# A change to a kernel

A Trainium2 kernel in raw Bass. Each change is traced through the code before it is run; then its result is given, and at the end why.

## The inputs

From the reference program:

~~~python
kernel_name = 'mk_seq_postln_d2_jaxref_r8_37ae21'
~~~

The reference program's inputs, by name, type and shape:

~~~text
L0_attn_x: float32 [4, 1024, 128]
L0_attn_t: float32 [512, 128]
L0_ffn_w_shared_in: float32 [128, 256]
L0_ffn_w_shared_out: float32 [128, 128]
L0_ffn_w1_shared: float32 [128, 256]
L0_ffn_w2: float32 [8, 128, 128]
L0_ffn_w_gate: float32 [128, 8]
L0_ffn_gate_bias: float32 [8]
L1_attn_phazor: float32 [128, 2]
L1_attn_phazor_init: float32 [128, 2]
L1_attn_last_conv_re: float32 [128]
L1_attn_last_conv_im: float32 [128]
L1_ffn_w_shared_in: float32 [128, 256]
L1_ffn_w_shared_out: float32 [128, 128]
L1_ffn_w1_shared: float32 [128, 256]
L1_ffn_w2: float32 [8, 128, 128]
L1_ffn_w_gate: float32 [128, 8]
L1_ffn_gate_bias: float32 [8]
~~~

## The kernel

This version passes the check below. Parts that the changes do not touch are left out, as marked.

~~~python
import numpy as np
import concourse.bass as bass
from concourse import mybir
from contextlib import ExitStack
F32 = mybir.dt.float32
BF16 = mybir.dt.bfloat16
ALU = mybir.AluOpType
ACT = mybir.ActivationFunctionType
AX = mybir.AxisListType
ADD, SUB, MUL = ALU.add, ALU.subtract, ALU.mult
P = 128
BATCH, TIME = 4, 1024
# ... lines 13 to 16 left out
GROUP = 512
TILES = GROUP // P
EXPERTS = 8
EPS = 1e-5
FFT = 1536
BLOCKS = 6
ORDER = [1, 5, 3, 2, 4, 0]
ROOT = float(np.sqrt(3.0) / 2)
HEADS = EXPERTS // 2
UNITS = 2 + 4 * TILES
SCALAR_PAIRS = (0, 1, 2, 3)
# ... lines 28 to 36 left out
VECTOR_OPS = vector_pair(TILES)
SCALAR_OPS = 2 * HEADS * len(SCALAR_PAIRS)
def forward_matrices():
    m = np.zeros((BLOCKS, 4, P, P))
# ... lines 41 to 52 left out
def inverse_matrices():
    m = np.zeros((BLOCKS, 4, P, P))
# ... lines 55 to 78 left out
def build(nc, d, out):
    ctx = ExitStack()
    with ctx:
# ... lines 82 to 88 left out
        u = [[conv[:, 2 * k + i, :] for i in range(2)] for k in range(BLOCKS)]
        z = u
        work = [conv[:, 12 + n, :] for n in range(16)]
        spec = [[conv[:, 28 + 2 * k + i, :] for i in range(2)] for k in range(BLOCKS)]
        prod = [[conv[:, 40 + 4 * r + i, :] for i in range(4)] for r in range(2)]
        late = [conv[:, 4 * n:4 * n + 4, :].rearrange("p a c -> p (a c)") for n in range(3)]
        fwd = sb("fwd", [P, BLOCKS, 4, P])
        inv = sb("inv", [P, BLOCKS, 4, P])
        filt = sb("filt", [P, 20, P])
        t_in = filt[:, 0:TAPS // P]
        t_u = filt[:, 4:16].rearrange("p (k i) c -> p k i c", k=BLOCKS)
# ... lines 100 to 102 left out
        t_spec = sb("t_spec", [P, BLOCKS, 2, P])
# ... lines 104 to 114 left out
        x1T = sb("x1T", [P, 2, GROUP])
# ... lines 116 to 119 left out
        part = sb("part", [P, 2, HEADS, 2, P])
# ... lines 121 to 131 left out
        SM = [[sb(f"sm{i}_{g}", [P, TILES, 2]) for g in range(2)] for i in range(2)]
# ... lines 133 to 140 left out
        phazor, phazor_init, last = sb("phazor", [P, 2]), sb("phazor_init", [P, 2]), sb("last", [P, 2])
# ... lines 142 to 151 left out
        def hidden_ps(unit, odd):
            if unit % 2 == 0:
                return ps[6], ps[7]
            first = (2 * odd + 2 * (unit == 1)) % 4
            return o_ps[first], o_ps[first + 1]
# ... lines 157 to 166 left out
        products, spectra, z_block, z_kept = sem("products"), sem("spectra"), sem("z_block"), sem("z_kept")
        dve_inv, pool_inv = sem("dve_inv"), sem("pool_inv")
# ... lines 169 to 172 left out
        dve_ln1, pool_ln1, normed1 = sem("dve_ln1"), sem("pool_ln1"), sem("normed1")
        tok_ready, ch_ready, ch_copied = sem("tok_ready"), sem("ch_ready"), sem("ch_copied")
        logits_done, dve_gate, exp_done = (sem(n) for n in ("logits_done", "dve_gate", "exp_done"))
        gate_done, up_done, silu_done, h_done = (sem(n) for n in ("gate_done", "up_done", "silu_done", "h_done"))
        o_ready, combined, weighed, part_added, y_done = (
            sem(n) for n in ("o_ready", "combined", "weighed", "part_added", "y_done"))
        driven, scanned, turned, added = sem("driven"), sem("scanned"), sem("turned"), sem("added")
        summed = sem("summed")
        tok4_free = [sem(f"tok4_free{g}") for g in range(2)]
        x_dram = d["L0_attn_x"].rearrange("b (n p) c -> p n b c", p=P)
        out_dram = out.rearrange("b (g n p) c -> p b g n c", p=P, g=2)
        T_DVE = ["delta", "re3", "V3", "A", "re1", "re5", "C", "V1", "V5", "Em", "Ep", "Fm", "Fp", "re2", "re4",
# ... lines 185 to 193 stand in the diff
        GATE_STEPS = 19
        LN_STEPS, LN1_STEPS = TILES + 5, NT + 5
        def s_next(i):
            return i * 2 + 1
        def s_mid(i):
            return i * 2
        def ch_use(i):
            if isinstance(i, int) and i == 0:
                return {1: (2, 3), 2: (4, 5), 3: (6, 7)}
            if isinstance(i, int) and i == BATCH - 1:
                return {2: (i * 6 + 2, i * 6 + 3), 3: (i * 6 + 4, i * 6 + 5)}
            return {1: (i * 6 + 3, i * 6 + 4), 2: (i * 6 + 2, i * 6 + 5), 3: (i * 6 + 6, i * 6 + 7)}
# ... lines 206 to 208 left out
        def early(n):
            return isinstance(n, int) and n < 2
        def double_tables(engine, queue, done, steps, j):
# ... lines 212 to 223 left out
            tick(engine.tensor_tensor(cosT[:, n:2 * n], cosT[:, n:2 * n], tmp[:, 0:n], SUB))
            tick(engine.tensor_tensor(sinT[:, n:2 * n], sinT[:, n:2 * n], tmp[:, 512:512 + n], ADD))
        def forward_transform(engine, queue, half, part):
            tt, scaled = engine.tensor_tensor, []
            def stt(out, a, factor, b, op0, op1):
                if half == 0:
                    return engine.scalar_tensor_tensor(out, a, factor, b, op0, op1)
                k = {0: 0, 1: 1, 2: 4, 3: 6}[part] + len(scaled)
# ... lines 232 to 240 left out
            def own(name):
                queue.wait_ge(fwd_step[half], after(FWD, name))
            if part == 0:
                have(0, 6)
                tt(d06, x[0], x[6], SUB).then_inc(fwd_step[half], 1)
                tt(E, x[0], x[6], ADD).then_inc(fwd_step[half], 1)
                have(2, 4)
                tt(d24, x[2], x[4], SUB).then_inc(fwd_step[half], 1)
# ... lines 249 to 251 left out
                tt(d15, x[1], x[5], SUB).then_inc(fwd_step[half], 1)
                own("d24")
                stt(A, d24, 0.5, d06, MUL, ADD).then_inc(fwd_step[half], 1)
            if part == 1:
                have(3, 7)
                own("d15")
                tt(B, d15, x[7], SUB).then_inc(fwd_step[half], 1)
                tt(H, s15, x[7], SUB).then_inc(fwd_step[half], 1)
                tt(F, s15, x[7], ADD).then_inc(fwd_step[half], 1)
                own("B")
                stt(u[1][0], B, ROOT, A, MUL, ADD).then_inc(fwd_step[half], 1)
                stt(u[5][0], B, -ROOT, A, MUL, ADD).then_inc(fwd_step[half], 1)
                own("H")
                stt(C, H, 0.5, x[3], MUL, ADD).then_inc(fwd_step[half], 1)
                tt(G, d15, x[7], ADD).then_inc(fwd_step[half], 1)
            if part == 2:
                own("C")
                stt(u[1][1], D, ROOT, C, MUL, ADD).then_inc(fwd_step[half], 1)
                stt(u[5][1], D, -ROOT, C, MUL, ADD).then_inc(fwd_step[half], 1)
                tt(u[3][0], d06, d24, SUB).then_inc(fwd_step[half], 1)
                tt(u[3][1], H, x[3], SUB).then_inc(fwd_step[half], 1)
                tt(Em, E, x[3], SUB).then_inc(fwd_step[half], 1)
                tt(Ep, E, x[3], ADD).then_inc(fwd_step[half], 1)
                tt(Fm, F, D, SUB).then_inc(fwd_step[half], 1)
            if part == 3:
                tt(Fp, F, D, ADD).then_inc(fwd_step[half], 1)
                own("G")
                tt(u[2][1], G, d24, ADD).then_inc(fwd_step[half], 1)
                tt(u[4][1], G, d24, SUB).then_inc(fwd_step[half], 1)
                own("Fp")
# ... lines 282 to 284 left out
                tt(u[0][1], Em, Fm, SUB).then_inc(fwd_step[half], 1)
# ... lines 286 to 319 left out
        def _(pe):
            mm = nc.tensor.matmul
            def filter_block(i):
                k = ORDER[i]
                if i >= 2:
                    pe.wait_ge(t_kept, i - 1)
                for o in range(2):
                    for q in range(2):
                        last = mm(t_ps[i % 2][:, o * P:(o + 1) * P], fwd[:, k, 2 * o + q, :], t_u[:, k, q, :],
                                  start=(q == 0), stop=(q == 1))
                last.then_inc(t_block, 1)
            def forward_block(half, i):
# ... lines 332 to 338 stand in the diff
                    for q in range(2):
                        last = mm(x_ps[i % 3][o], fwd[:, k, 2 * o + q, :], u[k][q], start=(q == 0), stop=(q == 1))
                last.then_inc(x_block, 1)
# ... lines 342 to 347 stand in the diff
                    pe.wait_ge(z_kept, 12 * half + 2 * (i - 2))
                for o in range(2):
                    for q in range(2):
                        last = mm(x_ps[i % 3][o], inv[:, k, 2 * o + q, :], spec[k][q], start=(q == 0), stop=(q == 1))
                last.then_inc(z_block, 1)
            def channels(norm, b, g):
                if norm == 1:
                    use = g if isinstance(b, int) and b == 0 else ch_use(b - 1)[1][g]
                else:
                    use = ch_use(b)[norm][g]
                if norm == 1:
                    pe.wait_ge(normed1, b * 2 + g + 1)
                else:
                    stage, n = norm_number(norm, b, g)
                    pe.wait_ge(normed[stage], n + 1)
                if not (isinstance(use, int) and use == 0):
                    pe.wait_ge(ch_copied, use)
                for t in range(TILES):
                    last = nc.tensor.transpose(to_ch[:, t * P:(t + 1) * P], (tok1, tok2, tok3)[norm - 1][:, g, t, :],
                                               ident[:])
                last.then_inc(ch_ready, 1)
            def to_tokens(zT, g, ready, count, read, value):
                pe.wait_ge(ready, count)
                pe.wait_ge(read, value)
                for t in range(TILES):
                    last = nc.tensor.transpose(to_tok[:, t * P:(t + 1) * P], zT[:, g, t * P:(t + 1) * P], ident[:])
                last.then_inc(tok_ready, 1)
            def logits(s, l, xT, use, read=None, value=None):
# ... lines 376 to 378 left out
                for t in range(2 * TILES):
                    last = mm(route_ps[:, t * EXPERTS:(t + 1) * EXPERTS],
                              xT[:, t // TILES, (t % TILES) * P:(t % TILES + 1) * P], w_gate[l][:],
                              start=True, stop=True)
                last.then_inc(logits_done, 1)
            def unit_read(n, u):
                pair, half, tile = (u - 2) // 4, (u - 2) // 2 % 2, u % 2
                if u < 2:
                    pe.wait_ge(combined, n * VECTOR_OPS + u + 1)
                elif half == 1 and pair in SCALAR_PAIRS:
                    pe.wait_ge(weighed, n * SCALAR_OPS + scalar_ops(pair, tile))
                else:
                    pe.wait_ge(combined, n * VECTOR_OPS + vector_ops(pair, half, tile))
            def hidden(s, l, xT, unit, use, last=None, odd=False):
                g, kind = unit // 2, unit % 2
                w = (w_sin[l], w_rin[l])[kind]
                gate_ps, up_ps = hidden_ps(unit, odd)
# ... lines 396 to 401 stand in the diff
                    unit_read(last, UNITS - 5 + unit)
                    unit_read(last, UNITS - 4 + unit)
                elif kind == 1:
                    pe.wait_ge(z_kept, 12 if isinstance(s, int) and s == 0 else 24)
                mm(gate_ps[:], w[:, 0:P], xT[:, g, :], start=True, stop=True).then_inc(gate_done, 1)
                mm(up_ps[:], w[:, P:2 * P], xT[:, g, :], start=True, stop=True).then_inc(up_done, 1)
            def experts(s, l, odd, hooks, after=None):
                pe.wait_ge(h_done, s * 4 + 4)
                unit = 0
                def bank(unit):
                    if unit >= 4:
                        unit_read(s, unit - 4)
                    elif after is not None:
                        pe.wait_ge(h_done, after * 4 + (2 if unit < 2 else 4))
# ... lines 416 to 418 left out
                for g in range(2):
                    o = bank(unit)
                    for t in range(TILES):
                        last = mm(o[:, t * P:(t + 1) * P], h_shared[l][:, g, t * P:(t + 1) * P], w_sout[l][:],
                                  start=True, stop=True)
                    last.then_inc(o_ready, 1)
# ... lines 425 to 431 left out
                            g, t = pair // 2, 2 * (pair % 2) + tile
                            mm(bank(unit)[:], h_routed[l][:, g, t * P:(t + 1) * P], w,
                               start=True, stop=True).then_inc(o_ready, 1)
                            unit += 1
            def tokens3(i, g, s):
                if g == 0:
                    to_tokens(zT, 0, added, i * 2 + 1, dve_gate, s * GATE_STEPS + 1)
                else:
                    to_tokens(zT, 1, added, i * 2 + 2, normed[0], norm_number(3, i, 0)[1] + 1)
            def experts0(i):
                experts(s_next(i), 0, True, {0: lambda: channels(3, i, 0), 2: lambda: channels(3, i, 1)})
# ... lines 443 to 462 stand in the diff
                ch = ch_use(i)
                for unit in range(4):
                    hidden(s_mid(i), 1, x3T, unit, i * 6 + 2, last=s_mid(i) - 1, odd=True)
                    if unit == 1:
                        channels(2, i, 0)
                if more:
                    channels(1, i + 1, 0)
                    for unit in range(4):
                        hidden(s_next(i), 0, x1T, unit, ch[1][unit // 2] + 1, last="hidden", odd=True)
                        if unit == 0:
                            channels(1, i + 1, 1)
                        if unit == 2:
                            channels(2, i, 1)
                    logits(s_next(i), 0, x1T, ch[1][1] + 1, dve_gate, s_mid(i) * GATE_STEPS + 1)
                s = s_next(i) if more else s_mid(i)
                hooks = {0: lambda: tokens3(i, 0, s), 2: lambda: tokens3(i, 1, s)}
                if not more:
                    hooks = {0: lambda: channels(2, i, 1), 1: hooks[0], 3: hooks[2]}
# ... lines 481 to 484 left out
            for n in range(BLOCKS):
                pe.wait_ge(fwd_loaded[n // 2], 16)
                filter_block(n)
                forward_block(0, n)
            pe.wait_ge(inv_loaded, 16)
            for n in range(BLOCKS):
                inverse_block(0, n)
            pe.wait_ge(const_loaded, 16 * 3)
            channels(1, 0, 0)
            channels(1, 0, 1)
            pe.wait_ge(weights_loaded[0], 16 * 6)
            logits(0, 0, x1T, 2)
            for unit in range(4):
                hidden(0, 0, x1T, unit, 2, odd=True)
# ... lines 499 to 503 left out
            final, use = 2 * BATCH - 1, ch_use(BATCH - 1)[3][0]
            for g in range(2):
                channels(3, BATCH - 1, g)
            logits(final, 1, x3T, use + 2, normed[0], norm_number(3, BATCH - 1, 1)[1] + 1)
            for unit in range(4):
                hidden(final, 1, x3T, unit, use + 2, last=final - 1)
            experts(final, 1, True, {}, after=final)
        @block.scalar
        def _(act):
            act.dma_start(phazor[:], d["L1_attn_phazor"]).then_inc(param_loaded, 16)
            act.dma_start(phazor_init[:], d["L1_attn_phazor_init"]).then_inc(param_loaded, 16)
            act.dma_start(last[:, 0:1], d["L1_attn_last_conv_re"].rearrange("(p o) -> p o", o=1)).then_inc(param_loaded, 16)
            act.dma_start(last[:, 1:2], d["L1_attn_last_conv_im"].rearrange("(p o) -> p o", o=1)).then_inc(param_loaded, 16)
# ... lines 517 to 526 left out
            def keep_inverse(half, i):
                act.wait_ge(z_block, 6 * half + i + 1)
                for o in range(2):
                    nc.scalar.activation(z[ORDER[i]][o], x_ps[i % 3][o], ACT.Copy).then_inc(z_kept, 1)
            def normalise1(b, g):
                act.wait_ge(pool_ln1, (b + 1) * 3)
                for t in range(TILES):
                    chunk = g * TILES + t
                    last = nc.scalar.activation(tok1[:, g, t, :], y_all[:, chunk, b, :], ACT.Identity,
                                                bias=sh1[:, b, chunk:chunk + 1], scale=rs1[:, b, chunk:chunk + 1])
                last.then_inc(normed1, 1)
            def normalise(norm, b, g):
                stage, n = norm_number(norm, b, g)
                if norm == 4:
                    act.wait_ge(tok4_free[g], (b + 1) * 16)
                act.wait_ge(pool_ln[stage], (n + 1) * 3)
                for t in range(TILES):
                    source = {2: y[0][:, g, t, :], 3: to_tok[:, t * P:(t + 1) * P], 4: y[1][:, g, t, :]}[norm]
                    last = nc.scalar.activation((tok2, tok3, tok4)[norm - 2][:, g, t, :], source, ACT.Identity,
                                                bias=SH[stage][g][:, t:t + 1], scale=RS[stage][g][:, t:t + 1])
                last.then_inc(normed[stage], 1)
# ... lines 548 to 550 left out
            def silu(s, unit, odd=False, first=False):
                act.wait_ge(gate_done, s * 4 + unit + 1)
                if not (first and unit < 2):
                    act.wait_ge(h_done, s * 4 + unit - 1)
                nc.scalar.activation(sil[:, unit % 2, :], hidden_ps(unit, odd)[0][:], ACT.Silu).then_inc(silu_done, 1)
# ... lines 556 to 558 left out
            def weigh(s, l, odd, pair, first=False):
                turn = SCALAR_PAIRS.index(pair)
                act.wait_ge(dve_gate, (s + 1) * GATE_STEPS)
                if not (first and turn < 2):
                    act.wait_ge(y_done, s * len(SCALAR_PAIRS) + turn - 1)
                for tile in range(2):
                    act.wait_ge(o_ready, s * UNITS + 2 + 4 * pair + 2 + tile + 1)
                    for e in range(HEADS, EXPERTS):
                        nc.scalar.activation(part[:, (turn + odd * len(SCALAR_PAIRS)) % 2, e - HEADS, tile, :],
                                             expert_out(odd, 1, tile, e), ACT.Copy,
                                             scale=gate_w[l][:, 2 * pair + tile, e:e + 1]).then_inc(weighed, 1)
            def experts0(i, mid=True):
                s, ch = s_next(i), ch_use(i)
# ... lines 572 to 574 left out
                if mid:
                    normalise(4, i - 1, 0)
                weigh(s, 0, True, 2)
                copy_channels(x3T, 1, ch[3][1])
                if mid:
                    normalise(4, i - 1, 1)
                weigh(s, 0, True, 3)
                normalise(2, i + 1, 0)
            def start():
                ch = ch_use(0)
                weigh(0, 0, False, 0, first=True)
                normalise1(1, 0)
                weigh(0, 0, False, 1, first=True)
                normalise1(1, 1)
                weigh(0, 0, False, 2)
                copy_channels(x1T, 0, ch[1][0])
                weigh(0, 0, False, 3)
# ... lines 592 to 610 stand in the diff
                exponentials(s_mid(i))
                silu(s_mid(i), 0, odd=True)
                silu(s_mid(i), 1, odd=True)
                copy_channels(x2T, 0, ch[2][0])
                if more:
                    normalise1(i + 1, 0)
                silu(s_mid(i), 2, odd=True)
                silu(s_mid(i), 3, odd=True)
                if more:
                    copy_channels(x1T, 0, ch[1][0])
                    normalise1(i + 1, 1)
                    silu(s_next(i), 0, odd=True)
                    copy_channels(x1T, 1, ch[1][1])
                normalise(2, i, 1)
                if more:
                    silu(s_next(i), 1, odd=True)
                    silu(s_next(i), 2, odd=True)
                copy_channels(x2T, 1, ch[2][1])
                if more:
                    silu(s_next(i), 3, odd=True)
                    exponentials(s_next(i))
                weigh(s_mid(i), 1, False, 0)
                normalise(3, i, 0)
# ... lines 634 to 636 left out
                normalise(3, i, 1)
                if more:
                    experts0(i)
            for n in range(BLOCKS):
                keep_inverse(0, n)
            normalise1(0, 0)
            normalise1(0, 1)
            copy_channels(x1T, 0, 0)
            copy_channels(x1T, 1, 1)
            exponentials(0)
            silu(0, 0, odd=True, first=True)
            silu(0, 1, odd=True, first=True)
            silu(0, 2, odd=True)
            silu(0, 3, odd=True)
# ... lines 651 to 654 left out
            final, use = 2 * BATCH - 1, ch_use(BATCH - 1)[3][0]
# ... lines 656 to 658 left out
            silu(final, 0)
            silu(final, 1)
            for g in range(2):
                normalise(4, BATCH - 2, g)
            silu(final, 2)
            silu(final, 3)
            for pair in SCALAR_PAIRS:
                weigh(final, 1, True, pair)
            for g in range(2):
                normalise(4, BATCH - 1, g)
        @block.gpsimd
        def _(pool):
# ... lines 671 to 694 left out
            for j in range(9):
# ... lines 696 to 701 left out
                tick(tt(zr[:, j + 1:j + 2], powers[:, j, 2:3], powers[:, j, 3:4], SUB))
# ... lines 703 to 705 left out
            tick(tt(col[:, 8:9], last[:, 1:2], i_, MUL))
            tick(tt(col[:, 9:10], last[:, 1:2], r, MUL))
            tick(tt(col[:, 12:13], last[:, 0:1], r, MUL))
            tick(tt(col[:, 13:14], last[:, 0:1], i_, MUL))
            pool.wait_ge(pool_tab, len(tab))
            tick(tt(col[:, 10:11], col[:, 12:13], col[:, 8:9], SUB))
            tick(tt(col[:, 11:12], col[:, 13:14], col[:, 9:10], ADD))
            assert len(tab) == TAB_STEPS
            def product_sums(half, i):
                k = ORDER[i]
                pool.wait_ge(products, 24 * half + 4 * (i + 1))
                tt(spec[k][0], prod[i % 2][0], prod[i % 2][1], SUB).then_inc(spectra, 1)
                tt(spec[k][1], prod[i % 2][2], prod[i % 2][3], ADD).then_inc(spectra, 1)
            def inverse_share(half):
                (R0, R6), (R1, S1), (R2, S2), (R3, S3), (R4, S4), (R5, S5) = z
                a, aR, p, uu, e, ep = work[0], work[10], work[4], work[6], work[8], work[11]
                y = [xy[:, n, half * HALF:(half + 1) * HALF] for n in range(CHUNKS)]
                done, kept = half * len(INV_POOL), 12 * half
                pool.wait_ge(dve_inv, half * len(INV_DVE) + after(INV_DVE, "a"))
                pool.wait_ge(z_kept, kept + 6)
# ... lines 726 to 732 stand in the diff
                tt(ep, e, p, ADD).then_inc(pool_inv, 1)
                pool.wait_ge(pool_inv, done + after(INV_POOL, "ep"))
                tt(y[0], ep, aR, ADD).then_inc(pool_inv, 1)
                tt(y[6], ep, aR, SUB).then_inc(pool_inv, 1)
            def scale_shift1(b):
                pool.wait_ge(dve_ln1, (b + 1) * LN1_STEPS)
                tt(ve1[:, b], vr1[:, b], eps[:], ADD).then_inc(pool_ln1, 1)
                pool.wait_ge(pool_ln1, b * 3 + 1)
                tt(rs1[:, b], ve1[:, b], half_neg[:], ALU.pow).then_inc(pool_ln1, 1)
                pool.wait_ge(pool_ln1, b * 3 + 2)
                tt(sh1[:, b], nm1[:, b], rs1[:, b], MUL).then_inc(pool_ln1, 1)
            def scale_shift(norm, b, g):
                stage, n = norm_number(norm, b, g)
                if not early(n):
                    pool.wait_ge(normed[stage], n - 1)
                pool.wait_ge(dve_ln[stage], (n + 1) * LN_STEPS)
                tt(VE[stage][g][:], VR[stage][g][:], eps[:, 0:TILES], ADD).then_inc(pool_ln[stage], 1)
                pool.wait_ge(pool_ln[stage], n * 3 + 1)
                tt(RS[stage][g][:], VE[stage][g][:], half_neg[:, 0:TILES], ALU.pow).then_inc(pool_ln[stage], 1)
                pool.wait_ge(pool_ln[stage], n * 3 + 2)
                tt(SH[stage][g][:], NM[stage][g][:], RS[stage][g][:], MUL).then_inc(pool_ln[stage], 1)
            def add_parts(s, l, odd, pair):
                turn = SCALAR_PAIRS.index(pair)
                p, done = part[:, (turn + odd * len(SCALAR_PAIRS)) % 2], (s * len(SCALAR_PAIRS) + turn) * 2
                pool.wait_ge(weighed, s * SCALAR_OPS + scalar_ops(pair, 1))
# ... lines 758 to 761 left out
                pool.wait_ge(combined, s * VECTOR_OPS + vector_ops(pair, 0, 1))
                out_ = y[l][:, pair // 2, 2 * (pair % 2):2 * (pair % 2) + 2, :]
                tt(out_, out_, p[:, 0], ADD).then_inc(y_done, 1)
            def drive_state(i, g, use, first=False):
                lo, hi = g * GROUP, (g + 1) * GROUP
                pool.wait_ge(ch_copied, use)
                if first:
                    pool.wait_ge(dve_tab, DVE_TAB_STEPS)
                else:
                    pool.wait_ge(added, i * 2)
                tt(drive[0][:, lo:hi], x2T[:, g, :], in_re[:, lo:hi], MUL).then_inc(driven, 1)
                tt(drive[1][:, lo:hi], x2T[:, g, :], in_im[:, lo:hi], MUL).then_inc(driven, 1)
            def turn_state(i, g):
                lo, hi = g * GROUP, (g + 1) * GROUP
                pool.wait_ge(scanned, i * 4 + 2 * g + 2)
                tt(drive[0][:, lo:hi], state[0][:, lo:hi], cosT[:, lo:hi], MUL).then_inc(turned, 1)
                tt(drive[1][:, lo:hi], state[1][:, lo:hi], sinT[:, lo:hi], MUL).then_inc(turned, 1)
            def experts0(i, mid=True):
                add_parts(s_next(i), 0, True, 0)
                if mid:
                    scale_shift(4, i - 1, 0)
                add_parts(s_next(i), 0, True, 1)
                if mid:
                    scale_shift(4, i - 1, 1)
                else:
                    scale_shift1(2)
                add_parts(s_next(i), 0, True, 2)
                scale_shift(2, i + 1, 0)
                add_parts(s_next(i), 0, True, 3)
                if not mid:
                    scale_shift1(3)
            def start():
                scale_shift1(1)
                add_parts(0, 0, False, 0)
                add_parts(0, 0, False, 1)
# ... lines 797 to 810 stand in the diff
                experts0(0, mid=False)
            def body(i, more=True):
                ch = ch_use(i)
                drive_state(i, 0, ch[2][0] + 1)
                scale_shift(2, i, 1)
                turn_state(i, 0)
                drive_state(i, 1, ch[2][1] + 1)
                turn_state(i, 1)
                scale_shift(3, i, 0)
                add_parts(s_mid(i), 1, False, 0)
                add_parts(s_mid(i), 1, False, 1)
                add_parts(s_mid(i), 1, False, 2)
                scale_shift(3, i, 1)
# ... lines 824 to 826 left out
                else:
                    scale_shift(4, i - 1, 0)
                    scale_shift(4, i - 1, 1)
            for n in range(BLOCKS):
# ... lines 831 to 840 left out
            for pair in range(4):
                if pair == 3:
                    scale_shift(4, BATCH - 1, 0)
                add_parts(final, 1, True, pair)
            scale_shift(4, BATCH - 1, 1)
        @block.vector
        def _(dve):
# ... lines 848 to 850 left out
            U = [[t_u[:, k, i, :] for i in range(2)] for k in range(BLOCKS)]
# ... lines 852 to 854 left out
            tt(U[3][0], t[0], t[2], SUB).then_inc(dve_t, 1)
            tt(U[3][1], t[1], t[3], SUB).then_inc(dve_t, 1)
# ... lines 857 to 864 left out
            tt(Em, t[0], t[3], SUB).then_inc(dve_t, 1)
            tt(Ep, t[0], t[3], ADD).then_inc(dve_t, 1)
            tt(U[4][1], t[1], t[2], SUB).then_inc(dve_t, 1)
# ... lines 868 to 872 left out
            tt(U[0][1], Em, U[4][1], SUB).then_inc(dve_t, 1)
            def keep_filter0():
                i = BLOCKS - 1
# ... lines 876 to 884 left out
            def multiply_spectra(half, i):
                k = ORDER[i]
                def wide(ap):
                    return ap.unsqueeze(1).to_broadcast([P, 2, P])
                if half == 0 and k != 0:
                    dve.wait_ge(t_kept, i + 1)
                dve.wait_ge(x_block, 6 * half + i + 1)
                if half == 1 or i >= 2:
                    dve.wait_ge(spectra, 12 * half + 2 * (i - 1))
                xr, xi = (x_ps[i % 3][o].rearrange("p (b c) -> p b c", b=2) for o in range(2))
                tr, ti = wide(t_spec[:, k, 0, :]), wide(t_spec[:, k, 1, :])
                t4 = wide(t_spec0[:, 0, :]) if k == 0 else tr
                pr = [q.rearrange("p (b c) -> p b c", b=2) for q in prod[i % 2]]
                tt(pr[0], xr, tr, MUL).then_inc(products, 1)
                tt(pr[1], xi, ti, MUL).then_inc(products, 1)
                tt(pr[2], xr, ti, MUL).then_inc(products, 1)
                tt(pr[3], xi, t4, MUL).then_inc(products, 1)
            def inverse_transform(half):
                (R0, R6), (R1, S1), (R2, S2), (R3, S3), (R4, S4), (R5, S5) = z
                a, rm, cc, sm, p, m, uu, v, e, o, aR, ep, t1, t2, f, g_ = work
                w, gv, q, r, qr, s_, qm, um = prod[0] + prod[1]
                y = [xy[:, n, half * HALF:(half + 1) * HALF] for n in range(CHUNKS)]
                kept = 12 * half
                def own(name):
                    dve.wait_ge(dve_inv, half * len(INV_DVE) + after(INV_DVE, name))
                def pools(name):
                    dve.wait_ge(pool_inv, half * len(INV_POOL) + after(INV_POOL, name))
                dve.wait_ge(z_kept, kept + 4)
                tt(a, R1, R5, ADD).then_inc(dve_inv, 1)
                tt(rm, R1, R5, SUB).then_inc(dve_inv, 1)
                tt(cc, S1, S5, ADD).then_inc(dve_inv, 1)
                tt(sm, S1, S5, SUB).then_inc(dve_inv, 1)
                dve.wait_ge(z_kept, kept + 6)
                dve.wait_ge(spectra, 12 * half + 12)
                own("cc")
                tt(t2, cc, S3, SUB).then_inc(dve_inv, 1)
                stt(r, cc, 0.5, S3, MUL, ADD).then_inc(dve_inv, 1)
# ... lines 922 to 933 stand in the diff
                stt(q, m, 0.5, o, MUL, ADD).then_inc(dve_inv, 1)
                tt(t1, o, m, SUB).then_inc(dve_inv, 1)
                own("t1")
                tt(y[3], t1, t2, ADD).then_inc(dve_inv, 1)
                pools("e")
                stt(f, p, -0.5, e, MUL, ADD).then_inc(dve_inv, 1)
                own("f")
                stt(w, sm, ROOT, f, MUL, ADD).then_inc(dve_inv, 1)
                own("w")
                tt(y[2], w, gv, ADD).then_inc(dve_inv, 1)
                tt(y[4], w, gv, SUB).then_inc(dve_inv, 1)
                tt(qr, q, r, ADD).then_inc(dve_inv, 1)
                tt(qm, q, r, SUB).then_inc(dve_inv, 1)
                own("qm")
                tt(y[1], qr, s_, ADD).then_inc(dve_inv, 1)
                tt(y[5], qr, s_, SUB).then_inc(dve_inv, 1)
                tt(y[7], qm, um, ADD).then_inc(dve_inv, 1)
            def moments1(b):
# ... lines 952 to 958 left out
                tt(dm1[:, b], even[:, :, 0], odd[:, :, 0], SUB).then_inc(dve_ln1, 1)
# ... lines 960 to 965 left out
            def moments(norm, b, g, s=None):
                stage, n = norm_number(norm, b, g)
                if norm == 3:
                    dve.wait_ge(tok_ready, b * 2 + g + 1)
                else:
                    dve.wait_ge(y_done, s * len(SCALAR_PAIRS) + sum(p // 2 <= g for p in SCALAR_PAIRS))
                    if g == 1:
                        dve.wait_ge(combined, (s + 1) * VECTOR_OPS)
                for t_ in range(TILES):
                    if norm == 3:
                        source = to_tok[:, t_ * P:(t_ + 1) * P]
                    else:
                        source = y[norm // 2 - 1][:, g, t_, :]
                    nc.vector.bn_stats(NB[stage][g][:, t_, :], source).then_inc(dve_ln[stage], 1)
                done = n * LN_STEPS
                even, odd = NB[stage][g][:, :, 1:3], NB[stage][g][:, :, 4:6]
                dve.wait_ge(dve_ln[stage], done + 4)
                tt(SM[stage][g][:], even, odd, ADD).then_inc(dve_ln[stage], 1)
                tt(DM[stage][g][:], even[:, :, 0], odd[:, :, 0], SUB).then_inc(dve_ln[stage], 1)
                if not early(n):
                    dve.wait_ge(pool_ln[stage], (n - 1) * 3)
                dve.wait_ge(dve_ln[stage], done + 5)
                ts_(NM[stage][g][:], SM[stage][g][:, :, 0], -0.5, None, MUL).then_inc(dve_ln[stage], 1)
                dve.wait_ge(dve_ln[stage], done + 6)
                stt(QM[stage][g][:], DM[stage][g][:], 0.25, DM[stage][g][:], MUL, MUL).then_inc(dve_ln[stage], 1)
                dve.wait_ge(dve_ln[stage], done + 8)
                stt(VR[stage][g][:], SM[stage][g][:, :, 1], 1.0 / P, QM[stage][g][:], MUL,
                    ADD).then_inc(dve_ln[stage], 1)
            def spread(ap):
                return ap.unsqueeze(2).to_broadcast([P, NT, EXPERTS])
            def route_shift(s, l):
# ... lines 997 to 1002 left out
                tt(logit[:], logit[:], spread(peak[:]), SUB).then_inc(dve_gate, 1)
# ... lines 1004 to 1032 left out
            def route(s, l, part):
                if part == 0:
                    route_softmax(s)
                elif part == 1:
                    route_pick(s, 0, prob)
                elif part == 2:
                    route_rest(s)
                elif part == 3:
                    route_pick(s, 1, rest)
                elif part == 4:
                    route_weights(s, l)
            def hidden(s, l, unit, odd=False):
                g, kind = unit // 2, unit % 2
                dve.wait_ge(silu_done, s * 4 + unit + 1)
                dve.wait_ge(up_done, s * 4 + unit + 1)
                dst = (h_shared, h_routed)[kind][l]
                tt(dst[:, g, :], hidden_ps(unit, odd)[1][:], sil[:, kind, :], MUL).then_inc(h_done, 1)
            def start_sum(s, l, odd, g, x, norm=None):
# ... lines 1051 to 1053 left out
                tt(y[l][:, g], o_ps[(g + 2 * odd) % 4][:].rearrange("p (t c) -> p t c", t=TILES), x[:, g],
                   ADD).then_inc(combined, 1)
            def combine(s, l, odd, pair):
# ... lines 1057 to 1059 left out
                for half in range(1 if pair in SCALAR_PAIRS else 2):
                    for e in range(half * HEADS, (half + 1) * HEADS):
                        for tile in range(2):
                            if e % HEADS == 0:
                                dve.wait_ge(o_ready, s * UNITS + 2 + 4 * pair + 2 * half + tile + 1)
                            if e == 0:
                                dve.wait_ge(combined, s * VECTOR_OPS + 2)
                            else:
                                dve.wait_ge(combined, s * VECTOR_OPS + done - 1)
                            sum_ = y[l][:, pair // 2, 2 * (pair % 2) + tile, :]
                            stt(sum_, expert_out(odd, half, tile, e), gate_w[l][:, 2 * pair + tile, e:e + 1], sum_,
                                MUL, ADD).then_inc(combined, 1)
                            done += 1
            def scan_state(i, g):
                lo, hi = g * GROUP, (g + 1) * GROUP
                for part in range(2):
                    dve.wait_ge(driven, i * 4 + 2 * g + part + 1)
                    start = col[:, 10 + part:11 + part] if g == 0 else state[part][:, lo - 1:lo]
                    nc.vector.tensor_tensor_scan(state[part][:, lo:hi], col[:, 6:7].to_broadcast([P, GROUP]),
                                                 drive[part][:, lo:hi], start, MUL, ADD).then_inc(scanned, 1)
            def add_state(i, g):
                lo, hi = g * GROUP, (g + 1) * GROUP
                dve.wait_ge(turned, i * 4 + 2 * g + 2)
                tt(drive[0][:, lo:hi], drive[0][:, lo:hi], drive[1][:, lo:hi], SUB).then_inc(summed, 1)
# ... lines 1084 to 1093 left out
            def input_factors():
# ... lines 1095 to 1103 left out
                table_tick(tt(in_im[:], in_im[:], tmp, SUB))
                assert len(table_steps) == DVE_TAB_STEPS, len(table_steps)
            def experts0(i, mid=True):
# ... lines 1107 to 1110 left out
                if mid:
                    moments(4, i - 1, 0, s_mid(i))
                    moments(4, i - 1, 1, s_mid(i))
# ... lines 1114 to 1117 left out
                if not mid:
                    moments1(3)
                moments(2, i + 1, 0, s)
                combine(s, 0, True, 3)
                route_shift(s + 1, 1)
            def start():
                for g in range(2):
                    start_sum(0, 0, False, g, tok1)
                combine(0, 0, False, 0)
                moments1(1)
                combine(0, 0, False, 1)
                input_factors()
# ... lines 1130 to 1156 stand in the diff
                moments(3, 0, 1)
                experts0(0, mid=False)
            def body(i, more=True):
                hidden(s_mid(i), 1, 0, odd=True)
                hidden(s_mid(i), 1, 1, odd=True)
                moments(2, i, 1, s_mid(i) - 1)
                hidden(s_mid(i), 1, 2, odd=True)
                route(s_mid(i), 1, 0)
                route(s_mid(i), 1, 1)
                hidden(s_mid(i), 1, 3, odd=True)
                scan_state(i, 0)
                route(s_mid(i), 1, 2)
                if more:
                    hidden(s_next(i), 0, 0, odd=True)
                route(s_mid(i), 1, 3)
                if more:
                    hidden(s_next(i), 0, 1, odd=True)
                route(s_mid(i), 1, 4)
                add_state(i, 0)
                if more:
                    hidden(s_next(i), 0, 2, odd=True)
                scan_state(i, 1)
                if more:
                    hidden(s_next(i), 0, 3, odd=True)
# ... lines 1181 to 1183 left out
                moments(3, i, 0)
                combine(s_mid(i), 1, False, 0)
                add_state(i, 1)
                if more:
                    route(s_next(i), 0, 0)
                combine(s_mid(i), 1, False, 1)
                if more:
                    route(s_next(i), 0, 1)
                    route(s_next(i), 0, 2)
                combine(s_mid(i), 1, False, 2)
                moments(3, i, 1)
                combine(s_mid(i), 1, False, 3)
                if more:
                    route(s_next(i), 0, 3)
                    route(s_next(i), 0, 4)
                    experts0(i)
                else:
                    moments(4, i - 1, 0, s_mid(i))
                    moments(4, i - 1, 1, s_mid(i))
            for part in range(4):
                forward_transform(nc.vector, dve, 0, part)
            for n in range(BLOCKS):
                if n == BLOCKS - 1:
                    keep_filter0()
                multiply_spectra(0, n)
            inverse_transform(0)
            dve.wait_ge(pool_inv, len(INV_POOL))
            dve.wait_ge(dve_inv, len(INV_DVE))
# ... lines 1212 to 1215 left out
            for unit in range(4):
                route(0, 0, unit)
                hidden(0, 0, unit, odd=True)
            route(0, 0, 4)
# ... lines 1220 to 1226 left out
            for unit in range(4):
                hidden(final, 1, unit)
                route(final, 1, unit)
            route(final, 1, 4)
            for g in range(2):
                start_sum(final, 1, True, g, tok3, norm_number(4, BATCH - 2, g))
            for pair in range(4):
                combine(final, 1, True, pair)
                if pair == 2:
                    moments(4, BATCH - 1, 0, final)
            moments(4, BATCH - 1, 1, final)
# ... lines 1238 to 1241 left out
def kernel(**inputs):
# ... lines 1243 to 1246 left out
    for name, value in [(n, inputs[n]) for n in INPUTS] + list(constants().items()):
        a = np.ascontiguousarray(value)
        arrays[f"in_{name}"] = a
        aps[name] = nc.dram_tensor(f"in_{name}", a.shape, mybir.dt.from_np(a.dtype), kind="ExternalInput").ap()
    out = nc.dram_tensor("out_0", (BATCH, TIME, P), F32, kind="ExternalOutput").ap()
# ... lines 1252 to 1254 left out
~~~

## The check

Each version is built for the chip and then run in the instruction-level simulator with its race detector on. The run must end, and the outputs must be finite and agree with the reference within bounds. A version can fail by a data race, a semaphore race, a deadlock, NaN or inf, wrong values, a read of memory that it has not written, or a refusal by the build. The simulator fills memory that was never written with NaN and refuses most reads of bytes that still belong to an earlier tile. The race detector takes semaphore waits and drains, with what follows from them, as order. Queue order serves between TensorE's matmuls and transposes, except in the row-tile case below; on another engine it does not order a compute instruction's write after an earlier compute instruction's read, whatever the distance. It also counts as data races, when nothing orders them, two engines on one PSUM bank and 32-partition quadrant, reads included; two matmuls from different row tiles of one tiling mode into one bank and quadrant; and two Pool instructions in which different Q7 cores both read or both write the same 16 partitions, the cores being counted from each operand's start partition. A wait on an engine's compute instruction covers its earlier compute instructions. Most reads of SBUF or PSUM bytes last written under another tensor's name are refused, padding included.

## Change 1, to the kernel above

~~~diff
--- before.py
+++ after.py
@@ -185,9 +185,9 @@
                  "k0", "k6"]
         FWD = ["d06", "E", "d24", "D", "s15", "d15", "A", "B", "H", "F", "re1", "re5", "C", "G", "V1", "V5",
                "re3", "V3", "Em", "Ep", "Fm", "Fp", "V2", "V4", "re2", "re4", "k0", "k6"]
-        INV_DVE = ["a", "rm", "cc", "sm", "t2", "r", "g", "v", "gv", "s", "um", "m", "o", "q", "t1", "y3",
+        INV_DVE = ["a", "rm", "cc", "sm", "t2", "r", "g", "v", "u", "gv", "m", "s", "um", "o", "q", "t1", "y3",
                    "f", "w", "y2", "y4", "qr", "qm", "y1", "y5", "y7"]
-        INV_POOL = ["aR", "p", "u", "e", "ep", "y0", "y6"]
+        INV_POOL = ["aR", "p", "e", "ep", "y0", "y6"]
         U_READY = {1: "V1", 5: "V5", 3: "V3", 2: "re2", 4: "re4", 0: "k6"}
         def after(steps, name):
             return steps.index(name) + 1
@@ -332,7 +332,8 @@
                 k = ORDER[i]
                 pe.wait_ge(fwd_step[half], after(FWD, U_READY[k]))
                 if half == 1 and i == 0:
-                    pe.wait_ge(h_done, 8)
+                    pe.wait_ge(combined, VECTOR_OPS)
+                    pe.wait_ge(weighed, SCALAR_OPS)
                 if i >= 3:
                     pe.wait_ge(products, 24 * half + 4 * (i - 2))
                 for o in range(2):
@@ -342,6 +343,8 @@
             def inverse_block(half, i):
                 k = ORDER[i]
                 pe.wait_ge(spectra, 12 * half + 2 * (i + 1))
+                if i == 0 and half == 1:
+                    pe.wait_ge(h_done, 8)
                 if i < 3:
                     pe.wait_ge(products, 24 * half + 4 * (i + 4))
                 else:
@@ -396,6 +399,10 @@
                 pe.wait_ge(ch_copied, use)
                 if unit == 2 or unit == 0 and not (isinstance(s, int) and s == 0):
                     pe.wait_ge(h_done, s * 4 + unit - 1)
+                elif kind == 1 and isinstance(last, str) and last == "spectra":
+                    pe.wait_ge(products, 48)
+                    if unit == 3:
+                        pe.wait_ge(h_done, s * 4 + 2)
                 elif kind == 1 and isinstance(last, str):
                     pe.wait_ge(h_done, s * 4 + unit - 3)
                 elif kind == 1 and last is not None:
@@ -443,20 +450,17 @@
                 logits(s_next(i) + 1, 1, x3T, ch_use(i)[3][1] + 1, normed[0], norm_number(3, i, 1)[1] + 1)
             def start():
                 experts(0, 0, False, {2: lambda: channels(1, 1, 0), 3: lambda: channels(1, 1, 1)}, after=0)
-                channels(2, 0, 0)
+                for n in range(BLOCKS):
+                    forward_block(1, n)
+                    if n in (1, 4):
+                        channels(2, 0, n // 3)
                 for unit in range(4):
-                    hidden(1, 0, x1T, unit, ch_use(0)[1][1] + 1, last=0)
-                    if unit == 1:
-                        channels(2, 0, 1)
+                    hidden(1, 0, x1T, unit, ch_use(0)[1][1] + 1, last="spectra")
                 logits(1, 0, x1T, ch_use(0)[1][1] + 1, dve_gate, 1)
                 for n in range(BLOCKS):
-                    forward_block(1, n)
-                tokens3(0, 0, 1)
-                for n in range(3):
                     inverse_block(1, n)
-                tokens3(0, 1, 1)
-                for n in range(3, BLOCKS):
-                    inverse_block(1, n)
+                    if n in (1, 3):
+                        tokens3(0, n // 2, 1)
                 pe.wait_ge(z_kept, 24)
                 experts0(0)
             def body(i, more=True):
@@ -592,19 +596,15 @@
                 copy_channels(x1T, 1, ch[1][1])
                 normalise(2, 0, 0)
                 copy_channels(x2T, 0, ch[2][0])
-                silu(1, 0)
                 normalise(2, 0, 1)
-                silu(1, 1)
-                silu(1, 2)
                 copy_channels(x2T, 1, ch[2][1])
-                silu(1, 3)
+                for unit in range(4):
+                    silu(1, unit)
                 exponentials(1)
-                for n in range(3):
+                for n in range(BLOCKS):
                     keep_inverse(1, n)
-                normalise(3, 0, 0)
-                for n in range(3, BLOCKS):
-                    keep_inverse(1, n)
-                normalise(3, 0, 1)
+                    if n in (2, 4):
+                        normalise(3, 0, n // 4)
                 experts0(0, mid=False)
             def body(i, more=True):
                 ch = ch_use(i)
@@ -726,7 +726,6 @@
                 tt(aR, a, R3, ADD).then_inc(pool_inv, 1)
                 pool.wait_ge(z_kept, kept + 10)
                 tt(p, R2, R4, ADD).then_inc(pool_inv, 1)
-                tt(uu, S2, S4, ADD).then_inc(pool_inv, 1)
                 pool.wait_ge(z_kept, kept + 12)
                 tt(e, R0, R6, ADD).then_inc(pool_inv, 1)
                 pool.wait_ge(pool_inv, done + after(INV_POOL, "e"))
@@ -797,14 +796,15 @@
                 add_parts(0, 0, False, 2)
                 scale_shift(2, 0, 0)
                 add_parts(0, 0, False, 3)
-                scale_shift(2, 0, 1)
-                drive_state(0, 0, ch_use(0)[2][0] + 1, first=True)
-                drive_state(0, 1, ch_use(0)[2][1] + 1, first=True)
-                turn_state(0, 0)
                 for n in range(BLOCKS):
                     product_sums(1, n)
                     if n == 1:
-                        turn_state(0, 1)
+                        scale_shift(2, 0, 1)
+                    if n == 3:
+                        drive_state(0, 0, ch_use(0)[2][0] + 1, first=True)
+                drive_state(0, 1, ch_use(0)[2][1] + 1, first=True)
+                turn_state(0, 0)
+                turn_state(0, 1)
                 scale_shift(3, 0, 0)
                 inverse_share(1)
                 scale_shift(3, 0, 1)
@@ -922,12 +922,13 @@
                 stt(g_, a, 0.5, R3, MUL, SUB).then_inc(dve_inv, 1)
                 dve.wait_ge(z_kept, kept + 10)
                 tt(v, S2, S4, SUB).then_inc(dve_inv, 1)
+                tt(uu, S2, S4, ADD).then_inc(dve_inv, 1)
                 own("v")
                 tt(gv, g_, v, ADD).then_inc(dve_inv, 1)
-                pools("u")
+                tt(m, R2, R4, SUB).then_inc(dve_inv, 1)
+                own("u")
                 stt(s_, rm, ROOT, uu, MUL, ADD).then_inc(dve_inv, 1)
                 stt(um, rm, -ROOT, uu, MUL, ADD).then_inc(dve_inv, 1)
-                tt(m, R2, R4, SUB).then_inc(dve_inv, 1)
                 dve.wait_ge(z_kept, kept + 12)
                 tt(o, R0, R6, SUB).then_inc(dve_inv, 1)
                 own("o")
@@ -1130,27 +1131,22 @@
                 combine(0, 0, False, 2)
                 moments(2, 0, 0, 0)
                 combine(0, 0, False, 3)
-                moments(2, 0, 1, 0)
-                hidden(1, 0, 0)
-                hidden(1, 0, 1)
-                scan_state(0, 0)
-                hidden(1, 0, 2)
-                hidden(1, 0, 3)
+                for n in range(BLOCKS):
+                    multiply_spectra(1, n)
+                    if n == 1:
+                        moments(2, 0, 1, 0)
+                for unit in range(4):
+                    hidden(1, 0, unit)
+                    if unit == 1:
+                        scan_state(0, 0)
                 route_shift(1, 0)
+                scan_state(0, 1)
                 add_state(0, 0)
-                multiply_spectra(1, 0)
-                scan_state(0, 1)
-                multiply_spectra(1, 1)
-                multiply_spectra(1, 2)
+                route(1, 0, 0)
                 add_state(0, 1)
-                multiply_spectra(1, 3)
-                route(1, 0, 0)
-                multiply_spectra(1, 4)
-                route(1, 0, 1)
-                multiply_spectra(1, 5)
+                for part in range(1, 5):
+                    route(1, 0, part)
                 moments(3, 0, 0)
-                for part in range(2, 5):
-                    route(1, 0, part)
                 inverse_transform(1)
                 dve.wait_ge(pool_inv, 2 * len(INV_POOL))
                 dve.wait_ge(dve_inv, 2 * len(INV_DVE))
~~~

### Trace

**Step 1. Hunks in order.**
- H1: name "u" moves from `INV_POOL` (now 6 names) to `INV_DVE` (now 26); these set the `dve_inv` and `pool_inv` counts.
- H2: `forward_block(1, 0)` waits `combined` VECTOR_OPS and `weighed` SCALAR_OPS instead of `h_done` 8; banks of `x_ps`.
- H3: `inverse_block(1, 0)` gains the `h_done` 8 wait.
- H4: `hidden` gains the "spectra" branch: `products` 48, and `h_done` s*4+2 for unit 3.
- H5: PE `start` has forward blocks with `channels(2, 0, g)`, then hidden, logits, and inverse blocks with `tokens3`.
- H6: ACT `start` groups the silus and puts `normalise(3, 0, g)` inside the `keep_inverse` loop.
- H7: Pool no longer computes `uu`.
- H8: Pool `start` moves `scale_shift(2, 0, 1)`, `drive_state` and `turn_state` around `product_sums`.
- H9: DVE computes `uu` and moves `m`.
- H10: DVE `start` runs `multiply_spectra(1, n)` first, then hidden, scans, routing, `moments(3, 0, 0)` and `inverse_transform(1)`.

**Step 2. H1, H7, H9: do the lists match the issue order?** DVE issues a, rm, cc, sm, t2, r, g, v, uu, gv, m, s, um, o, q, t1, y3, f, w, y2, y4, qr, qm, y1, y5, y7, which is 26 and equals the list. `own("u")` waits for 9, after `uu`, and `rm` is number 2. `own("v")` is 8 and covers g and v before `gv`. `q` reads m (11) and o (14) after `own("o")`. Pool issues aR, p, e, ep, y0, y6, which is 6, and `pools("e")` is 3. S2 and S4 are kept at index 4 of ORDER, so `kept + 10` covers them. `uu` is an SBUF slice and legal on DVE. Its rewrite in half 1 follows `dve.wait_ge(dve_inv, len(INV_DVE))`. The Pool forward transform of half 1 may use work[6] and rewrites z; its waits against half 0 are among left-out lines. The lists themselves agree.

**Step 3. H2 to H4: are the PSUM banks free?** Bank assignment is left out. `hidden` of odd units waits on `z_kept` for s = 0 while even units do not, which points to `x_ps` lying in the `o_ps` banks. Forward block 0 waits for every DVE read (`combined`) and every ACT read (`weighed`) of s = 0. Units 1 and 3 then write `o_ps` after `products` 48, the last read of `x_ps` by `multiply_spectra(1, 5)`. Inverse block 0 waits `h_done` 8, and each `h_done` follows `silu_done`, so both hidden readers are past. Bank ownership passes cleanly under that layout.

**Step 4. H5, H8, H10, first part: can the forward phase stall?** PE runs F0, F1, channels(2,0,0), F2, F3, F4, channels(2,0,1), F5.
- channels(2,0,0) needs `ch_copied` 4 and the first norm-2 `normed`. Pool does `scale_shift(2, 0, 0)` before `add_parts` of pair 3, so ACT gets there.
- channels(2,0,1) needs `ch_copied` 5 and the second `normed`. That needs `scale_shift(2, 0, 1)`, which stands after `product_sums(1, 1)` and needs `products` 32 and `moments(2, 0, 1)`. DVE issues those after M1, whose `x_block` 8 comes from F1. Met.
- M2 needs `spectra` 14, M3 needs 16, M4 needs 18 and M5 needs 20. Product sums 0 to 3 give these, all before `drive_state(0, 0)`.
- `drive_state(0, 0)` needs `ch_copied` 5, from the copy after channels(2,0,0). Met.

No cycle appears up to F5.

**Step 5. Hidden and scans.** Unit 0 waits `h_done` 3, unit 1 `products` 48, unit 2 `h_done` 5, unit 3 `h_done` 6. ACT's silus follow `copy_channels(x2T, 1, ...)`, fed by channels(2,0,1) already issued. `scan_state(0, 0)` needs `driven` 1 and 2, and `scan_state(0, 1)` needs 3 and 4 from a `drive_state` that no longer waits for the first scan. Is `state[part][:, 511:512]` then read unordered? Formerly `add_state(0, 0)` stood between and waited for `turned` 2. Now `route_shift(1, 0)` stands between. It subtracts a `peak` that it makes itself, so a wait on `dve_gate` would cover the first scan, but lines 997 to 1002 are left out. This remains a possible race, not a shown one.

**Step 6. Inverse phase, first trips.** PE issues inverse 0 and 1, then `tokens3(0, 0, 1)` with `added` 1 and `dve_gate` 20, both met by DVE before `moments(3, 0, 0)`. Then come inverse 2 and 3, where inverse 3 waits `z_kept` 14. ACT keeps 0, 1 and 2 (`z_kept` 18) and calls `normalise(3, 0, 2 // 4 = 0)`. Its Pool producer `scale_shift(3, 0, 0)` follows `turn_state(0, 1)` and `moments(3, 0, 0)`, which needs `tok_ready` 1. Met. `tokens3(0, 1, 1)` then has its `normed` value, and inverse 4 and 5 issue: `z_kept` 16 and 18 are there.

**Step 7. Inverse phase, trip n = 4.** ACT keeps 3 and 4, so `z_kept` = 12 + 10 = 22. The new line `if n in (2, 4): normalise(3, 0, n // 4)` calls `normalise(3, 0, 1)` before `keep_inverse(1, 5)`. It executes `act.wait_ge(pool_ln[stage], (n + 1) * 3)`. Could an earlier scale_shift satisfy this? Each one adds three and checks itself against `n * 3 + 1` and `n * 3 + 2`, so the value needs `scale_shift(3, 0, 1)` itself.

Pool's order, printed as context in the diff, is `scale_shift(3, 0, 0)`, `inverse_share(1)`, `scale_shift(3, 0, 1)`. `inverse_share(1)` executes `pool.wait_ge(z_kept, kept + 12)` with kept = 12, so it needs 24.

Only `keep_inverse` increments `z_kept`, and increments 23 and 24 come from `keep_inverse(1, 5)`, queued on ACT behind the blocked normalise. ACT waits for Pool, and Pool waits for ACT.

DVE closes a second cycle. `moments(3, 0, 1)` stands after `inverse_transform(1)`, which executes `dve.wait_ge(z_kept, kept + 12)` before `o`, also 24. So even the input of `scale_shift(3, 0, 1)` could not arrive. Before the change ACT kept index 5 and only then called `normalise(3, 0, 1)`.

**Step 8. Remaining place.** PE issues inverse 5 and stops at `pe.wait_ge(z_kept, 24)`, so it cannot free ACT either.

**Step 9. Weighing.** The counts, banks and forward phase trace through. The scan order of step 5 rests on left-out lines and is only possible. The cycle of step 7 is met on every schedule, with `z_kept` held at 22. The forecast is a hang in the start phase, with ACT, Pool, DVE and PE all waiting.

Verdict before the run: it deadlocks (chance of passing: 2 in 100).

### Result

The version deadlocked.

~~~text
DeadlockException: Deadlock detected!
simulate(): machine quiescent with 27 timeline(s) still parked — deadlock:
  core 0 I-1201: parked on SemWait { wait: SyncWait { sync_type: semaphore, id: 145, ant_name: Some("pool_ln_set0"), wait_mode: sem_ge_imm, wait_value: Some(12), wait_reg: None }, receive_overhead_ns: 8 }
  core 0 I-2158: parked on SemWait { wait: SyncWait { sync_type: semaphore, id: 137, ant_name: Some("z_kept"), wait_mode: sem_ge_imm, wait_value: Some(24), wait_reg: None }, receive_overhead_ns: 35 }
[cut]
~~~

## Trying a fix

Step 7 found this fault. The `pool_ln_set0` wait for 12 is `normalise(3, 0, 1)` on ACT, number 3 of its stage. The `z_kept` wait for 24 is one of those that Pool, DVE and PE reach; the cut message does not say which. `keep_inverse(1, 5)` must come first.

~~~diff
--- before.py
+++ after.py
@@ -604,5 +604,5 @@
                 for n in range(BLOCKS):
                     keep_inverse(1, n)
-                    if n in (2, 4):
+                    if n in (2, 5):
                         normalise(3, 0, n // 4)
                 experts0(0, mid=False)
~~~

ACT now keeps block 5 before the second call, so `z_kept` reaches 24 and Pool, DVE and PE go on; 5 // 4 is still 1, and the call at n = 2 is untouched. The second scan reads the end of the first with only `route_shift(1, 0)` between them, which likely waits on a later DVE step. Left-out waits around `uu` are a smaller risk. A pass is likely. Chance of passing: 82 in 100.

The patched version passed the check.

The run confirms that the start phase ends once block 5 is kept first; the patched version was not run on a chip. The patch cures the fault. It gives up only the place of the second `normalise` ahead of the last `keep_inverse`, where its wait could never be met. "only `route_shift(1, 0)` between them" is false: `hidden(1, 0, 2)` and `hidden(1, 0, 3)` also stand between the scans. What `route_shift` waits for was a guess at left-out lines.

## Why change 1 failed

The rule comes from the code: a wait must not stand ahead, on its own queue, of the increments its producer needs. Before the change ACT finished its `keep_inverse` loop before `normalise(3, 0, 1)`, and that order protected these lines.

A chip would hang too: the cycle is made of real semaphore waits, and the Trainium skill's page on debugging hangs lists unsatisfiable waits as a cause. Not run on a chip.

The trace in hindsight. The forecast before the first run was right, and by the real cause: step 7 decided it, and step 8 adds PE's wait.

Two false statements, neither of which touches the verdict. Step 2 says "S2 and S4 are kept at index 4 of ORDER". ORDER is `[1, 5, 3, 2, 4, 0]`, so block 2 is kept at index 3 and only block 4 at index 4; `kept + 10` covers both. Step 5 says that the second `drive_state` "no longer waits for the first scan". It did not wait for it before either: in the old `start`, `drive_state(0, 1, ...)` stood ahead of `turn_state(0, 0)`, and with `first=True` it waits only for `ch_copied` and `dve_tab`. The waits that the change removed from between the two scans are those of `add_state(0, 0)` and `multiply_spectra(1, 0)` on DVE.

Step 3's bank layout was inferred from waits, the layout lines being left out. Step 2's remark on the Pool forward transform and step 5's doubt about `state` also rest on left-out lines. The patched version keeps the changed scan order and passed, so the checker found no race there.

To carry over. When a normalise or similar consumer is moved into a loop that also gives increments, compare the loop's count at that trip with the largest value its producers wait for before they give what the consumer needs, on every engine in the chain.
